# A change to a kernel

A Trainium2 kernel in raw Bass for eight cores. Each change is traced through the code before it is run; then its result is given, and at the end why.

## The inputs

From the reference program:

~~~python
kernel_name = 'mk_macaron_d2_jaxref_r4_1ac6cd'
~~~

The reference program's inputs, by name, type and shape, before any split over the cores:

~~~text
L0_attn_x: float32 [2, 2048, 256]
L0_attn_norm1_w: float32 [256]
L0_attn_norm2_w: float32 [256]
L0_attn_in_proj_w: float32 [1280, 256]
L0_attn_out_proj_w: float32 [256, 256]
L0_attn_fc_w: float32 [1024, 256]
L0_attn_proj_w: float32 [256, 1024]
L0_ffn_gamma: float32 [256]
L0_ffn_beta: float32 [256]
L0_ffn_w_q: float32 [2048, 256]
L0_ffn_keys: float32 [8, 64, 2, 128]
L0_ffn_key_in: float32 [4096, 256]
L0_ffn_key_out: float32 [4096, 256]
L1_attn_wq: float32 [16, 256, 16]
L1_attn_bq: float32 [16, 1, 16]
L1_attn_wk: float32 [16, 256, 16]
L1_attn_bk: float32 [16, 1, 16]
L1_attn_wv: float32 [16, 256, 16]
L1_attn_bv: float32 [16, 1, 16]
L1_attn_wo: float32 [256, 256]
L1_attn_bo: float32 [256]
L1_ffn_gate_W: float32 [256, 8]
L1_ffn_gate_b: float32 [8]
L1_ffn_expert_W: float32 [8, 256, 256]
L1_ffn_expert_b: float32 [8, 256]
~~~

## The kernel

This version passes the check below. Parts that the changes do not touch are left out, as marked.

~~~python
from contextlib import ExitStack
import numpy as np
import concourse.bass as bass
from concourse import mybir
F32 = mybir.dt.float32
F16 = mybir.dt.float16
BF16 = mybir.dt.bfloat16
U32 = mybir.dt.uint32
U16 = mybir.dt.uint16
ALU = mybir.AluOpType
ACT = mybir.ActivationFunctionType
AX_X = mybir.AxisListType.X
P = 128
D = 256
DH = D // P
LN_EPS = 1e-5
def wait_count(eng, sem, count):
    if count > 0:
        eng.wait_ge(sem, count)
# ... lines 20 to 23 left out
class Chip:
# ... lines 25 to 34 left out
    def sb(self, name, shape, dt=F32):
        return self.stack.enter_context(self.nc.sbuf_tensor(f"{self.name}_{name}", shape, dt))
    def ps(self, name, shape, dt=F32):
        return self.stack.enter_context(self.nc.psum_tensor(f"{self.name}_{name}", shape, dt))
    def sem(self, name):
        self.sems.append(self.nc.alloc_semaphore(name=f"{self.name}_{name}"))
        return self.sems[-1]
# ... lines 42 to 53 left out
def row_statistics(c, st, NT, mean, rstd, var_eps=None, x=None, x_in=None):
    Q = NT // 4
    w = [c.sb(f"rows_w{i}", [P, NT]) for i in range(4)]
# ... lines 57 to 61 left out
    def statistics(dve):
        for t in range(NT if x_in is not None else 0):
# ... lines 64 to 67 left out
        m0, v0, m1, v1 = (st[:, 0:NT, k] for k in (1, 2, 4, 5))
        dve.tensor_tensor(w[0][:], m0, m1, ALU.add)
        dve.tensor_tensor(w[1][:], m0, m1, ALU.subtract)
# ... lines 71 to 97 left out
def peer_ffn(nc, name, x, st, ident, ident16, NALL, NT, w, yT_dram, keys_dram, x_in=None):
    gamma, beta, w_q, keysT, key_inT, key_out = w
    H, K, NK, KD = 8, 8, 64, 128
    NE = NK * NK
    NJ = NE // P
    JG = 4
    NG = NJ // JG
    HK = H * K
    S = 2 * H * NK
    HM = P // 4
    MQ = P // 2 // NG
    WS = 4096.0
    KS = 64.0
    PS = 16.0
    RING = 4
    LAG = 3
    LEAD = 4
    with Chip(nc, name) as c:
        SPLIT_KEYS = x_in is not None
        keyin = c.sb("keyin", [P, 2, DH * NE], F16)
        keyout = c.sb("keyout", [P, 2, NJ * D], F16)
        wcp = c.sb("wcp", [P, 2, DH, S], F16)
        shift = c.sb("shift", [P, S], F16)
        shift_rows = c.sb("shift_rows", [P, P], F16)
        RT = LEAD + 1
        yTp = c.sb("yTp", [P, RT, 2, DH, P], F16)
        y_in = [c.sem(f"y_in{k}") for k in range(RT)]
        def load_y(sp, u):
            sp.dma_start(yTp[:, u % RT].rearrange("p q h n -> p (q h n)"), yT_dram[u, :, :]).then_inc(y_in[u % RT], 16)
# ... lines 127 to 132 left out
        KEYS = tuple((buf, which, part) for which, buf in enumerate((keyin, keyout)) for part in range(2))
        with Chip(nc, name + "a") as a:
# ... lines 135 to 141 left out
            yTh = a.sb("yTh", [P, RY, 2, DH, 2, P], F16)
            wc = a.sb("wc", [P, DH, S])
            shift_wide, shift_high = a.sb("shift_wide", [P, S]), a.sb("shift_high", [P, S], F16)
# ... lines 145 to 152 left out
            psT = a.ps("psT", [P, RY, 512])
            psW = a.ps("psW", [P, 2, 512])
# ... lines 155 to 165 left out
            KEPT = NT // 2
# ... lines 167 to 184 left out
            with nc.Block() as block:
# ... lines 186 to 205 left out
                def key_rest(dve, i):
                    dve.wait_ge(key_high, i + 1)
                    dve.scalar_tensor_tensor(out=piece_of(keyin, 1, i), in0=raw[:, i % RAW, :], scalar=KS,
                                             in1=piece_of(keyin, 0, i), op0=ALU.mult, op1=ALU.subtract
                                             ).then_inc(keys_low, 1)
                @block.gpsimd
                def _(pool):
# ... lines 213 to 215 left out
                    for i in range(PAIRS):
                        if i < KEPT:
                            pool.wait_ge(yT_ready, i + 1)
                            pool.tensor_tensor(yTh[:, i % RY, 1], yT[:, i % RY], yTh[:, i % RY, 0], ALU.subtract
                                               ).then_inc(y_low, 1)
                @block.vector
                def _(dve):
                    statistics(dve)
                    def y_pair(i, k):
                        wait_count(dve, transposed, i - RY + 1)
                        for a in range(2):
                            t = 2 * i + a
                            ins = dve.tensor_scalar(y[:, i % RY, a, :], tile_of(x, t), mean[:, one(t)], rstd[:, one(t)],
                                                    ALU.subtract, ALU.mult)
# ... lines 230 to 259 left out
                    dve.tensor_tensor(xbias[:], gb[:, 1, :], rt[:], ALU.subtract)
                    dve.tensor_scalar(xscale[:], xscale[:], KS, None, ALU.mult)
# ... lines 262 to 264 left out
                    for h in range(DH):
                        dve.wait_ge(scaled_high, h + 1)
                        dve.scalar_tensor_tensor(out=wcp[:, 1, h, :], in0=wc[:, h, :], scalar=xscale[:, h:h + 1],
                                                 in1=wcp[:, 0, h, :], op0=ALU.mult, op1=ALU.subtract)
                    dve.wait_ge(shift_copied, 2)
                    dve.tensor_tensor(shift[:], shift_wide[:], shift_high[:], ALU.subtract)
# ... lines 271 to 306 left out
                def _(act):
                    root(act)
                    def yT_pair(i, k):
# ... lines 310 to 313 left out
                        if i < KEPT:
                            act.activation(yTh[:, i % RY, 0].rearrange("p h a n -> p (h a n)"), psT[:, i % RY, :], ACT.Copy)
                        act.activation(yT[:, i % RY].rearrange("p h a n -> p (h a n)"), psT[:, i % RY, :], ACT.Copy
                                       ).then_inc(yT_ready, 1)
                        if SPLIT_KEYS:
                            act.wait_ge(keys_in[i % RAW], 16 * (i // RAW + 1))
                            act.activation(piece_of(keyin, 0, i), raw[:, i % RAW, :], ACT.Copy, scale=KS
# ... lines 321 to 323 left out
                    for n, pairs in enumerate(FOLDS):
                        pairs_of(act, FOLDS[n - 1] if n else 2, pairs, yT_pair)
                        act.wait_ge(folded, n + 1)
                        act.activation(wc[:, n // 2, (n % 2) * 512:(n % 2 + 1) * 512], psW[:, n % 2, :],
                                       ACT.Copy).then_inc(fold_copied, 1)
# ... lines 329 to 332 left out
                    for h in range(DH):
                        act.activation(wcp[:, 0, h, :], wc[:, h, :], ACT.Identity, scale=xscale[:, h:h + 1]
                                       ).then_inc(scaled_high, 1)
                    for n in range(2):
                        act.wait_ge(shift_done, n + 1)
                        act.activation(shift_high[:, n * 512:(n + 1) * 512], psW[:, n, :], ACT.Copy, scale=KS)
                        act.activation(shift_wide[:, n * 512:(n + 1) * 512], psW[:, n, :], ACT.Copy, scale=KS
                                       ).then_inc(shift_copied, 1)
        with Chip(nc, name + "b") as b:
# ... lines 342 to 344 left out
            topf = b.sb("topf", [P, K, 2 * H], F16)
            pairs = b.sb("pairs", [P, H * K * K])
            pair = pairs[:].rearrange("p (h a b) -> p h a b", h=H, a=K)
            hot = pairs[:].bitcast(F16).rearrange("p (k n) -> p k n", k=K)
# ... lines 349 to 351 left out
            ixy = b.sb("ixy", [P, 2, HK], F16)
            upper = b.sb("upper", [P, 2, HK], F16)
# ... lines 354 to 359 left out
            cat = b.sb("cat", [P, NC, 2, HK], F16)
            catT = b.sb("catT", [P, 2, NC, P // 2], F16)
            iota8 = b.sb("iota8", [P, K, 2 * HK], U16)
            MI = 4
            MB = HM // MI
            iota64 = b.sb("iota64", [P, NK, MI], F16)
            left = b.sb("left", [P, 2, MB, P, MI], F16)
            right = b.sb("right", [P, 2, 2, MB, 2 * NJ, MI], F16)
# ... lines 368 to 377 stand in the diff
            expo_ready, ex_ready, cat_ready, cat_turned, catT_ready = (
                b.sem(n) for n in ("expo_ready", "ex_ready", "cat_ready", "cat_turned", "catT_ready"))
# ... lines 380 to 386 stand in the diff
            SPLITS = {(-LEAD, NG - 1): 4, (1 - LEAD, 0): 2, (1 - LEAD, 1): 2, (1 - LEAD, 2): 2,
                      (2 - LEAD, 0): 3, (2 - LEAD, 1): 3}
            assert sum(SPLITS.values()) == PIECES and JG * P == PIECE
            def splits(t, g):
                first = sum(n for at, n in SPLITS.items() if at < (t, g))
                return range(first, first + SPLITS.get((t, g), 0) if SPLIT_KEYS else first)
            def run(eng, step):
                for t in range(-LEAD, NT):
# ... lines 395 to 400 stand in the diff
                    pool.iota(iota8[:], [[1, K], [0, 2 * HK]], base=0, channel_multiplier=0)
                    pool.iota(iota64[:], [[1, NK], [0, MI]], base=0, channel_multiplier=0,
                              allow_small_or_imprecise_dtypes=True).then_inc(consts, 1)
                    def step(t, i, k=None):
                        for g in range(NG):
                            for i in splits(t, g):
                                pool.wait_ge(out_high, i + 1)
                                pool.tensor_tensor(piece_of(keyout, 1, i), G[:, i % RING, :], piece_of(keyout, 0, i),
                                                   ALU.subtract).then_inc(out_low, 1)
                    run(pool, step)
                @block.sync
                def _(sp):
                    def load_out_keys(i):
                        wait_count(sp, out_low, i - RING + 1)
                        src = key_out.rearrange("(c j) d -> c (j d)", j=NJ)
                        sp.dma_start(G[:, i % RING, :], src[:, i * PIECE:(i + 1) * PIECE]).then_inc(out_in[i % RING], 16)
                    def step(t, i, k=None):
                        k = t % 2 if k is None else k
                        u = t + LEAD
                        if has(u) and u >= LEAD:
                            wait_count(sp, o_done, NG * (u - RT + 1))
# ... lines 422 to 434 left out
                def _(pe):
                    PASSES = ((0, 0), (0, 1), (1, 0))
                    def experts(t, g, k, i):
                        if g == 0:
# ... lines 439 to 453 stand in the diff
                            pe.wait_ge(out_low, PIECES)
                        if g == 0:
                            wait_count(pe, x_added, t - 1)
                        for j in range(JG):
                            jj = g * JG + j
                            for n, (gp, kp) in enumerate(PASSES):
                                mm = pe.matmul(psX[:, k, 0:D], GP[:, g % RING, gp, j * P:(j + 1) * P],
                                               keyout[:, kp, jj * D:(jj + 1) * D],
                                               start=(jj == 0 and n == 0), stop=(jj == NJ - 1 and n == 2))
                        mm.then_inc(prod_used, 1)
                    def build(u, q):
                        h = q // (NG // 2)
                        pe.wait_ge(factors_ready, 2 * u + h + 1)
                        wait_count(pe, A_ready, NG * u + q - 1)
                        for n in range(MQ):
                            mb, mi = divmod((q * MQ + n) % HM, MI)
# ... lines 470 to 473 left out
                    def similarities(u, s):
                        pe.wait_ge(y_in[u % RT], 16 * (u // RT + 1))
                        wait_count(pe, sim_copied, 2 * u + s)
                        cols = slice(s * 512, (s + 1) * 512)
                        for h in range(DH):
                            for n, (wp, yp) in enumerate(PASSES):
                                pe.matmul(psS[:], yTp[:, u % RT, yp, h, :], wcp[:, wp, h, cols],
                                          start=(h == 0 and n == 0), stop=False)
                        pe.matmul(psS[:], shift_rows[:], shift[:, cols], start=False, stop=True).then_inc(sims_done, 1)
                    def turn(u):
                        pe.wait_ge(cat_ready, u + 1)
                        wait_count(pe, catT_ready, u)
                        for n in range(NC):
                            mm = pe.transpose(psI[:, n * P:(n + 1) * P], cat[:, n, :, :].rearrange("p s n -> p (s n)"),
                                              ident16[:])
                        mm.then_inc(cat_turned, 1)
                    def step(t, i, k=None):
                        k = t % 2 if k is None else k
                        for g in range(NG):
                            if has(t):
                                experts(t, g, k, i)
                            if g == 1 and has(t + 2):
                                turn(t + 2)
                            if has(t + 1):
                                build(t + 1, g)
                            if g >= LAG and has(t):
                                combine(t, g - LAG, k)
                            if g < LAG and has(t - 1):
# ... lines 502 to 508 stand in the diff
                def _(act):
                    def split_high(t, g):
                        for i in splits(t, g):
                            act.wait_ge(out_in[i % RING], 16 * (i // RING + 1))
                            act.activation(piece_of(keyout, 0, i), G[:, i % RING, :], ACT.Copy, scale=KS)
                            act.activation(G[:, i % RING, :], G[:, i % RING, :], ACT.Copy, scale=KS).then_inc(out_high, 1)
# ... lines 515 to 537 stand in the diff
                                wait_count(act, factors_ready, 2 * v - 2)
                                for s in range(2):
                                    src = psI[64 * s:64 * s + 64, 0:NC * P].rearrange("p (n s m) -> p n s m", n=NC, s=2)
                                    ins = act.activation(catT[64 * s:64 * s + 64, k, :, :], src[:, :, s, :], ACT.Copy)
                                ins.then_inc(catT_ready, 1)
                            if has(t + 1):
                                act.wait_ge(built, NG * (t + 1) + g + 1)
                                wait_count(act, prod_ready, NG * t)
                                dst = A[:, 1 - k, :, :].rearrange("p j (s m) -> p j s m", s=2)[:, :, :, g * MQ:(g + 1) * MQ]
                                src = psA[:, g % 2, :].rearrange("p (m s j) -> p j s m", s=2, j=NJ)
                                act.activation(dst, src, ACT.Copy, scale=PS / WS).then_inc(A_ready, 1)
                            if g == 6 and has(t + 3):
                                act.wait_ge(expo_ready, t + 4)
                                act.activation(ex[:], expo[:], ACT.Exp, scale=1 / KS).then_inc(ex_ready, 1)
                            if g in (4, 6) and has(u):
                                half = g // 6
                                act.wait_ge(sims_done, 2 * u + half + 1)
                                wait_count(act, sim_used, u)
# ... lines 556 to 561 stand in the diff
                    def product(t, g, k):
# ... lines 563 to 575 stand in the diff
                        def row(n):
                            return catT[:, k, n, ms].rearrange("p (b i) -> p b i", i=MI).unsqueeze(2).broadcast_to([P, MB, NK, MI])
                        if stage == 0:
                            dve.wait_ge(catT_ready, u + 1)
                            wait_count(dve, built, NG * (u - 1) + (NG // 2) * (h + 1))
# ... lines 581 to 590 left out
                    def picks(u, g):
# ... lines 592 to 608 left out
                        elif g == 3:
                            dve.drain()
                            dve.tensor_tensor(expo[:], best[:], best[:, 0:1, :].broadcast_to([P, K, H]),
                                              ALU.subtract).then_inc(expo_ready, 1)
# ... lines 613 to 625 left out
                        elif g == 6:
# ... lines 627 to 633 left out
                            dve.tensor_scalar(upper[:, 1, :], ixy[:, 1, :], float(NJ), 1.0, ALU.is_ge, ALU.subtract)
                        else:
# ... lines 636 to 648 left out
                                op0=ALU.mult, op1=ALU.mult)
                            weighted(wt[:].rearrange("p (k h) -> p k h", h=H))
                            for n in range(2):
                                weighted(cat[:, 3, n, :].rearrange("p (k h) -> p k h", h=H))
                            dve.tensor_scalar(cat[:, 1, :, :], cat[:, 0, :, :], -float(NK), None, ALU.add)
                            dve.drain()
                            dve.tensor_tensor(cat[:, 4, :, :], twice(wt[:]), cat[:, 3, :, :], ALU.subtract
                                              ).then_inc(cat_ready, 1)
                    def add_x(t, k):
                        dve.wait_ge(prod_used, NG * t + NG)
                        xt = tile_of(x, t)
                        dve.scalar_tensor_tensor(out=xt, in0=psX[:, k, 0:D], scalar=0.5 / (PS * KS), in1=xt,
                                                 op0=ALU.mult, op1=ALU.add).then_inc(x_added, 1)
                    def row_stats(t):
                        dve.bn_stats(st[:, t, :], x[:, t, :])
                    def step(t, i, k=None):
                        k = t % 2 if k is None else k
                        for g in range(NG):
                            if g == LAG + 1 and has(t - 1):
                                add_x(t - 1, 1 - k)
                            if g == 3 and has(t + 1):
                                factors(t + 1, 1, 3, 1 - k)
                            if g == 7 and has(t + 2):
                                factors(t + 2, 0, 3, k)
                            if has(t):
                                product(t, g, k)
                            if g < 3 and has(t + 1):
                                factors(t + 1, 1, g, 1 - k)
                            if 4 <= g < 7 and has(t + 2):
                                factors(t + 2, 0, g - 4, k)
                            if g == LAG + 2 and (has(t - 1) or has(t + 3)):
                                dve.drain()
                                if has(t - 1):
# ... lines 682 to 694 stand in the diff
def moe_ffn(nc, name, x, st, ident, NT, w, tokens=None, x_stored=None):
    gate_w, gate_b, expert_w, expert_b = w
    E, KTOP = 8, 2
    SCORE_EPS, W_MIN = 1e-4, 0.1
    KS = 512.0
    PASSES = ((0, 0), (0, 1), (1, 0))
    GT = 4
    NGR = NT // GT
    DUOS = 2 * E // 2
    with Chip(nc, name) as c:
        mean, rstd = c.sb("mean", [P, NT]), c.sb("rstd", [P, NT])
        ew = c.sb("ew", [P, DH, E * D])
        ewp = c.sb("ewp", [P, 2, DH, E * D], F16)
# ... lines 708 to 714 left out
        yTp = c.sb("yTp", [P, 2, 2, GT, DH, P], F16)
# ... lines 716 to 727 left out
        psY = c.ps("psY", [P, 2, 2, 512])
        psT = c.ps("psT", [P, 512])
        psL = c.ps("psL", [P, 512])
        psG = c.ps("psG", [P, 512])
        psB = c.ps("psB", [P, 512])
        w_in, consts = c.sem("w_in"), c.sem("consts")
        y_ready, turned, turn_copied = c.sem("y_ready"), c.sem("turned"), c.sem("turn_copied")
        w_high, w_split, parts_ready = c.sem("w_high"), c.sem("w_split"), c.sem("parts_ready")
# ... lines 736 to 745 left out
        def has(n):
            return 0 <= n < NGR
# ... lines 748 to 760 left out
        _, statistics, root = row_statistics(c, st, NT, mean, rstd)
        with nc.Block() as block:
            @block.gpsimd
            def _(pool):
                pool.iota(iota[:], [[1, E]], base=0, channel_multiplier=0).then_inc(consts, 1)
                def step(n, k):
                    for half in range(2 if has(n + 1) else 0):
                        pool.wait_ge(turn_copied, turns_before(n + 1) + half + 1)
                        tiles = slice(2 * half, 2 * half + 2)
                        pool.tensor_tensor(yTp[:, 1 - k, 1, tiles, :, :], yT[:, 1 - k, tiles, :, :],
                                           yTp[:, 1 - k, 0, tiles, :, :], ALU.subtract).then_inc(parts_ready, 1)
# ... lines 772 to 784 left out
            def _(pe):
# ... lines 786 to 822 left out
                def duo(n, u, k):
# ... lines 824 to 826 left out
                    if ep == 0:
                        pe.wait_ge(parts_ready, 2 * n + tp + 1)
                    wait_count(pe, duo_used, DUOS * n + u - 1)
                    for a in range(2):
                        for h in range(DH):
                            for q, (yp, wp) in enumerate(PASSES):
                                mm = pe.matmul(psY[:, u % 2, a, :], yTp[:, k, yp, 2 * tp + a, h, :],
# ... lines 834 to 852 left out
            def _(act):
                root(act)
                def copy_tiles(n, half, k):
                    act.wait_ge(turned, turns_before(n) + half + 1)
                    tiles = slice(2 * half, 2 * half + 2)
                    act.activation(yT[:, k, tiles, :, :].rearrange("p a h n -> p (a h n)"), psT[:], ACT.Copy)
                    act.activation(yTp[:, k, 0, tiles, :, :].rearrange("p a h n -> p (a h n)"), psT[:], ACT.Copy
                                   ).then_inc(turn_copied, 1)
                def copy_comb(n):
                    act.wait_ge(turned, turns_of_comb(n) + 1)
                    wait_count(act, bias_done, 2 * n)
                    act.activation(combT[:].rearrange("e a n -> e (a n)"), psT[0:E, :], ACT.Copy
                                   ).then_inc(turn_copied, 1)
                def step(n, k):
# ... lines 867 to 869 left out
                    if n == -1:
                        act.wait_ge(w_in, 16 * (3 + DH))
                        for h in range(DH):
                            act.activation(ewp[:, 0, h, :], ew[:, h, :], ACT.Copy, scale=KS).then_inc(w_high, 1)
# ... lines 874 to 883 left out
            def _(dve):
                statistics(dve)
                def normalise(n):
                    wait_count(dve, turned, turns_before(n - 1) + 2 if n > 0 else 0)
                    for a in range(GT):
                        t = GT * n + a
                        ins = dve.tensor_scalar(y[:, a, :], tile_of(x, t), mean[:, one(t)], rstd[:, one(t)],
                                                ALU.subtract, ALU.mult)
                    ins.then_inc(y_ready, 1)
                def route_scores(n):
# ... lines 894 to 898 left out
                    dve.tensor_tensor(diff[:], score[:], big[:].unsqueeze(2).broadcast_to([P, GT, E]), ALU.subtract
                                      ).then_inc(diff_ready, 1)
                def route_weights(n, k, piece):
# ... lines 902 to 917 left out
                    else:
# ... lines 919 to 923 left out
                        dve.tensor_scalar(prob[:], prob[:], W_MIN, 0.5 / KTOP / KS, ALU.max, ALU.mult)
# ... lines 925 to 931 left out
                def combine(n, u, k):
                    ep, tp = u % (E // 2), u // (E // 2)
                    for q in range(2):
                        e = 2 * ep + q
                        dve.drain()
                        if q == 0:
                            dve.wait_ge(duo_done, DUOS * n + u + 1)
                        for a in range(2):
                            ta = 2 * tp + a
                            xt = tile_of(x, GT * n + ta)
                            ins = dve.scalar_tensor_tensor(out=xt, in0=psY[:, u % 2, a, q * D:(q + 1) * D],
                                                           scalar=comb[:, k, ta, e:e + 1], in1=xt,
                                                           op0=ALU.mult, op1=ALU.add)
                    ins.then_inc(duo_used, 1)
                def add_bias(n, half):
# ... lines 947 to 949 left out
                    xt = x[:, t:t + 2, :].rearrange("p a n -> p (a n)")
                    dve.tensor_tensor(xt, psB[:], xt, ALU.add).then_inc(bias_added, 1)
                dve.wait_ge(consts, 1)
                def step(n, k):
                    if n == -1:
                        normalise(0)
                        for h in range(DH):
                            dve.wait_ge(w_high, h + 1)
                            dve.scalar_tensor_tensor(out=ewp[:, 1, h, :], in0=ew[:, h, :], scalar=KS, in1=ewp[:, 0, h, :],
                                                     op0=ALU.mult, op1=ALU.subtract).then_inc(w_split, 1)
                        dve.tensor_scalar(eb[:], eb[:], KS, None, ALU.mult).then_inc(w_split, 1)
                    for u in range(DUOS):
                        if has(n):
                            combine(n, u, k)
# ... lines 964 to 986 left out
def recurrent_block(nc, name, x, st, ident, NT, SEQ, w):
# ... lines 988 to 992 left out
    NS = NT // GT
# ... lines 994 to 997 left out
    KS = 512.0
# ... lines 999 to 1001 left out
    with Chip(nc, name) as c:
        mean, rstd, var_eps = c.sb("mean", [P, NT]), c.sb("rstd", [P, NT]), c.sb("var_eps", [P, NT])
# ... lines 1004 to 1011 left out
        wip = c.sb("wip", [P, 2, DH, PARTS * D], F16)
        wfp = c.sb("wfp", [P, 2, DH, F], F16)
        wpp = c.sb("wpp", [P, 2, MF, D], F16)
        n1, n2 = c.sb("n1", [P, DH]), c.sb("n2", [P, DH])
        scale1 = c.sb("scale1", [P, NT])
        t1, t2, t3 = c.sb("t1", [P, NT]), c.sb("t2", [P, NT]), c.sb("t3", [P, NT])
# ... lines 1018 to 1023 left out
        h1p = c.sb("h1p", [P, 2, DH, SEG], F16)
# ... lines 1025 to 1037 left out
        h2p = c.sb("h2p", [P, 2, DH, SEG], F16)
        hidp = c.sb("hidp", [P, 2, MF, SEG], F16)
        PR = 3
        psR = c.ps("psR", [P, PR, 512])
        psT = c.ps("psT", [P, 512])
        psX = c.ps("psX", [P, 2, 512])
        psM = c.ps("psM", [P, 2, 512])
# ... lines 1045 to 1059 left out
        def before(n, uses):
            return sum(uses(e) for e in range(-2, n))
        def proj_base(n):
            return before(n, lambda e: TILES_P * runs(e + 1) + MF * runs(e - 1) + DH * runs(e))
# ... lines 1064 to 1067 left out
        def turns_h1(n):
            return before(n, lambda e: 2 * runs(e - 1) + 2 * runs(e + 2))
# ... lines 1070 to 1079 left out
        _, statistics, root = row_statistics(c, st, NT, mean, rstd, var_eps)
        with nc.Block() as block:
            @block.gpsimd
            def _(pool):
# ... lines 1084 to 1100 left out
                def low_turned(src, parts, base, done):
                    for half in range(2):
                        cols = slice(2 * half * P, 2 * (half + 1) * P)
                        pool.wait_ge(turn_copied, base + half + 1)
                        pool.tensor_tensor(parts[:, 1, :, cols], src[:, :, cols], parts[:, 0, :, cols], ALU.subtract
                                           ).then_inc(done, 1)
                def step(n, k):
                    if runs(n + 2):
                        low_turned(h1T, h1p, turns_h1(n), h1_parts)
                    if runs(n - 1):
                        low_turned(h2T, h2p, turns_h2(n), h2_parts)
                        for m in range(MF):
                            pool.wait_ge(hid_high, MF * (n - 1) + m + 1)
                            pool.tensor_tensor(hidp[:, 1, m, :], hid[:, m, :], hidp[:, 0, m, :], ALU.subtract
# ... lines 1115 to 1120 left out
            def _(pe):
# ... lines 1122 to 1143 left out
                def step(n, k):
                    if runs(n - 1):
                        pe.wait_ge(mixed_ready, n)
                        wait_count(pe, x1_ready, n - 1)
                        for t in range(GT):
                            for hh in range(DH):
                                mm = pe.matmul(psX[:, t // 2, (t % 2) * D:(t % 2 + 1) * D],
# ... lines 1151 to 1153 left out
                    if runs(n + 1):
# ... lines 1155 to 1157 left out
                        for m in range(TILES_P):
                            at = proj_base(n) + m
                            wait_count(pe, emptied, at - PR + 1)
                            for hh in range(DH):
                                for e, (wpart, hpart) in enumerate(PASSES):
                                    mm = pe.matmul(psR[:, at % PR, :], wip[:, wpart, hh, m * P:(m + 1) * P],
# ... lines 1164 to 1169 left out
                    if runs(n):
                        pe.wait_ge(qq_ready, n + 1)
                        for hh in range(DH):
                            at = rms_base(n) + hh
                            wait_count(pe, emptied, at - PR + 1)
                            pe.matmul(psR[:, at % PR, :], heads[:], qq[:, hh, :], start=True, stop=True
# ... lines 1176 to 1186 left out
                    if runs(n - 1):
# ... lines 1188 to 1190 left out
                        for m in range(MF):
                            at = fc_base(n) + m
                            wait_count(pe, emptied, at - PR + 1)
                            for hh in range(DH):
                                for e, (wpart, hpart) in enumerate(PASSES):
                                    mm = pe.matmul(psR[:, at % PR, :], wfp[:, wpart, hh, m * P:(m + 1) * P],
# ... lines 1197 to 1201 left out
            def _(act):
# ... lines 1203 to 1206 left out
                def copy_turned(dst, parts, base, half):
# ... lines 1208 to 1210 left out
                    act.activation(dst[:, :, cols], src, ACT.Copy)
                    act.activation(parts[:, 0, :, cols], src, ACT.Copy).then_inc(turn_copied, 1)
                def mean_square(n):
# ... lines 1214 to 1219 left out
                    act.activation(root2[:], ms[:], ACT.Sqrt, bias=r_eps[:], scale=1.0 / D).then_inc(root2_ready, 1)
                def hid_parts_high(n, m):
                    act.wait_ge(emptied, fc_base(n) + m + 1)
                    act.activation(hidp[:, 0, m, :], hid[:, m, :], ACT.Copy).then_inc(hid_high, 1)
                def step(n, k):
                    if runs(n + 1):
                        wait_count(act, mixed_ready, n)
                        for m in range(TILES_P):
# ... lines 1228 to 1233 left out
                            if part in "qv":
                                ins = act.activation(dst, src, ACT.Copy, scale=1 / KS)
# ... lines 1236 to 1254 left out
                    if runs(n - 1):
# ... lines 1256 to 1260 left out
                        for m in range(MF):
                            act.wait_ge(filled, fc_base(n) + m + 1)
                            act.activation(hid[:, m, :], psR[:, (fc_base(n) + m) % PR, :], ACT.Silu, scale=1 / KS).then_inc(emptied, 1)
# ... lines 1264 to 1266 left out
                    if n in (-2, -1):
                        for e, (w, parts) in enumerate(SPLIT):
                            if (e == 0) == (n == -2):
                                act.wait_ge(w_scaled, min(e + 1, 2))
                                act.activation(parts[:, 0, :, :], w, ACT.Copy, scale=KS).then_inc(w_high, 1)
                run(act, step)
            @block.vector
            def _(dve):
# ... lines 1275 to 1394 left out
                def split_rest(e):
                    w, parts = SPLIT[e]
                    dve.wait_ge(w_high, e + 1)
                    dve.scalar_tensor_tensor(out=parts[:, 1, :, :], in0=w, scalar=KS, in1=parts[:, 0, :, :],
                                             op0=ALU.mult, op1=ALU.subtract).then_inc(weights_ready, 1)
# ... lines 1400 to 1426 left out
def attention(nc, name, x, st, ident, identb, NB, NOWN, w, q_dram, k_dram, max_dram):
    wqk, bqk, wv, bv, woT, bo = w
    NH, HD = 16, 16
    NT = NB + NOWN
# ... lines 1431 to 1438 left out
    SCALE = float(1.0 / np.sqrt(HD))
    KB = 4
# ... lines 1441 to 1443 left out
    NG = NT // GT
    NGK = NB // GT
    HEADS_M = P // HD
    assert NB == KB * ST and SQ == 512 and GT * P == 512
    with Chip(nc, name) as c:
        vaug = c.sb("vaug", [P, NH, NB, HD + 1])
        att = c.sb("att", [P, NH, ST, HD])
        with Chip(nc, name + "a") as a:
# ... lines 1452 to 1474 left out
            with nc.Block() as block:
# ... lines 1476 to 1479 left out
                def _(sp):
                    loads(sp)
                    for g in range(NG):
                        sp.wait_ge(split_ready, g + 1)
                        dst, at = (k_dram, g * 512) if g < NGK else (q_dram, 0)
# ... lines 1485 to 1489 left out
                    for k in range(2):
                        sp.wait_ge(stored[k], 16 * 3 * DH * len(range(k, NG, 2)))
# ... lines 1492 to 1580 left out
        LEAD = 2
        RQ = LEAD + 3
        RP = 4
        with Chip(nc, name + "b") as u_:
# ... lines 1585 to 1599 left out
            psO = u_.ps("psO", [P, 512])
# ... lines 1601 to 1606 left out
            LAG = 2
# ... lines 1608 to 1618 left out
            with nc.Block() as block:
# ... lines 1620 to 1651 left out
                def _(pe):
# ... lines 1653 to 1662 left out
                    def by_key(n, t, kb):
                        at = NB * n + KB * t + kb
                        if t == 0 and kb == 0:
                            pe.wait_ge(m_in, 16 * (n + 1))
                        wait_count(pe, exp_ready, at - 2)
# ... lines 1668 to 1708 left out
                def _(act):
                    for n in steps:
                        for t in range(ST):
                            if runs(n):
                                wait_count(act, pv_done, ST * n + t - RP + 1)
                                for kb in range(KB):
                                    at = NB * n + KB * t + kb
                                    act.wait_ge(keys_done, at + 1)
                                    act.activation(pt[:, (ST * n + t) % RP, kb, :], psE[:, at % 3, :], ACT.Exp,
                                                   scale=SCALE).then_inc(exp_ready, 1)
                            if t == 1 and runs(n - 1):
                                act.wait_ge(pv_done, ST * n)
                                wait_count(act, o_turned, n - 1)
                                act.activation(oS[:], psO[:], ACT.Copy).then_inc(o_copied, 1)
                @block.vector
                def _(dve):
                    dve.wait_ge(consts, 1)
                    part_of = lambda j: mcat[:, j * ST:(j + 1) * ST]
                    def maxima(v):
# ... lines 1728 to 1738 left out
                        dve.tensor_tensor(part_of(2), mr[:], part_of(1), ALU.subtract).then_inc(m_ready, 1)
# ... lines 1740 to 1765 left out
        with Chip(nc, name + "c") as o:
# ... lines 1767 to 1773 left out
            with nc.Block() as block:
# ... lines 1775 to 1779 left out
                def _(dve):
# ... lines 1781 to 1787 left out
                    for t in range(ST):
                        dve.wait_ge(projected, t + 1)
                        xt = x[:, NB + t, :]
                        dve.tensor_tensor(xt, psY[:, t % 2, 0:D], xt, ALU.add).then_inc(added, 1)
# ... lines 1792 to 1859 left out
def build(nc, a, out, q_dram, k_dram, max_dram, yT_dram, keys_dram):
    tokens = out.rearrange("(t p) d -> p t d", p=P)
    x_in = a["x"].rearrange("(t p) d -> p t d", p=P)
    NALL, NB, NOWN = x_in.shape[1], SEQ // P, tokens.shape[1]
# ... lines 1864 to 1867 left out
    with Chip(nc, "all") as c:
        x, st = c.sb("x", [P, NALL, D]), c.sb("st", [P, NALL, 6])
        ident, ident16, identb = c.sb("ident", [P, P]), c.sb("ident16", [P, P], F16), c.sb("identb", [P, P], BF16)
# ... lines 1871 to 1880 left out
def kernel(L0_attn_x, L0_attn_norm1_w, L0_attn_norm2_w, L0_attn_in_proj_w, L0_attn_out_proj_w, L0_attn_fc_w,
# ... lines 1882 to 1899 left out
    B, S, _ = L0_attn_x.shape
# ... lines 1901 to 1903 left out
    for core in range(CORES):
# ... lines 1905 to 1913 left out
    q_dram = nc.dram_tensor("q_scratch", (16, 3, D // 16, own), BF16, kind="Internal").ap()
    k_dram = nc.dram_tensor("k_scratch", (16, 3, D // 16, S), BF16, kind="Internal").ap()
# ... lines 1916 to 1921 left out
~~~

## The check

Each version is built for the chip and then run in the instruction-level simulator with its race detector on. The run must end, and the outputs must be finite and agree with the reference within bounds. A version can fail by a data race, a semaphore race, a deadlock, NaN or inf, wrong values, a read of memory that it has not written, or a refusal by the build. The simulator fills memory that was never written with NaN and refuses most reads of bytes that still belong to an earlier tile.

## Change 1, to the kernel above

~~~diff
--- before.py
+++ after.py
@@ -368,10 +368,12 @@
             A = b.sb("A", [P, 2, NJ, P])
             G = b.sb("G", [P, RING, JG * P])
             GP = b.sb("GP", [P, RING, 2, JG * P], F16)
-            psO = b.ps("psO", [P, 2, 512])
+            neg_ident = b.sb("neg_ident", [P, P], F16)
+            BANKS = 3
+            psO = b.ps("psO", [P, BANKS, 512])
             psA = b.ps("psA", [P, 2, 512])
             psS = b.ps("psS", [P, 512])
-            psX = b.ps("psX", [P, 2, 512])
+            psX = b.ps("psX", [P, 2, D])
             psI = b.ps("psI", [P, 1024], F16)
             sims_done, sim_copied, sim_used = (
                 b.sem(n) for n in ("sims_done", "sim_copied", "sim_used"))
@@ -380,7 +382,8 @@
             factors_ready, built, A_ready = b.sem("factors_ready"), b.sem("built"), b.sem("A_ready")
             o_done, gelu_done, prod_ready, prod_used, x_added = (
                 b.sem(n) for n in ("o_done", "gelu_done", "prod_ready", "prod_used", "x_added"))
-            high_ready, parts_ready = b.sem("high_ready"), b.sem("parts_ready")
+            high_ready, rest_ready, parts_ready = b.sem("high_ready"), b.sem("rest_ready"), b.sem("parts_ready")
+            neg_ready = b.sem("neg_ready")
             consts = b.sem("consts")
             out_in = [b.sem(f"out_in{k}") for k in range(RING)]
             out_high, out_low = b.sem("out_high"), b.sem("out_low")
@@ -395,6 +398,10 @@
                     step(t, t // 2)
             def has(t):
                 return 0 <= t < NT
+            def bank(t, g):
+                return psO[:, (NG * t + g) % BANKS, :]
+            def before(t, g, back):
+                return divmod(NG * t + g - back, NG)
             with nc.Block() as block:
                 @block.gpsimd
                 def _(pool):
@@ -439,15 +446,21 @@
                             pe.wait_ge(y_in[t % RT], 16 * (t // RT + 1))
                         if t == 0 and g == 0 and not SPLIT_KEYS:
                             pe.wait_ge(keys_there, 16 * len(KEYS))
-                        wait_count(pe, gelu_done, NG * t + g - 1)
+                        wait_count(pe, parts_ready, NG * t + g + 1 - BANKS)
                         for j in range(JG):
                             for h in range(DH):
                                 at = h * NE + (g * JG + j) * P
                                 for n, (kp, yp) in enumerate(PASSES):
-                                    mm = pe.matmul(psO[:, g % 2, j * P:(j + 1) * P], keyin[:, kp, at:at + P],
-                                                   yTp[:, t % RT, yp, h, :], start=(h == 0 and n == 0),
-                                                   stop=(h == DH - 1 and n == 2))
+                                    mm = pe.matmul(bank(t, g)[:, j * P:(j + 1) * P], keyin[:, kp, at:at + P],
+                                                   yTp[:, t % RT, yp, h, :], start=(j == 0 and h == 0 and n == 0),
+                                                   stop=False, skip_group_check=True)
                         mm.then_inc(o_done, 1)
+                    def subtract(t, g):
+                        if t == 0 and g == 0:
+                            pe.wait_ge(neg_ready, 1)
+                        pe.wait_ge(high_ready, NG * t + g + 1)
+                        pe.matmul(bank(t, g), neg_ident[:], GP[:, g % RING, 0, :], start=False, stop=True,
+                                  skip_group_check=True).then_inc(rest_ready, 1)
                     def combine(t, g, k):
                         pe.wait_ge(parts_ready, NG * t + g + 1)
                         if t == 0 and g == 0 and SPLIT_KEYS:
@@ -502,7 +515,10 @@
                                 combine(t - 1, NG - LAG + g, 1 - k)
                             if g in (3, 5) and has(t + LEAD):
                                 similarities(t + LEAD, g // 5)
+                            if has(before(t, g, 1)[0]):
+                                subtract(*before(t, g, 1))
                     run(pe, step)
+                    subtract(NT - 1, NG - 1)
                     for g in range(NG - LAG, NG):
                         combine(NT - 1, g, 1)
                 @block.scalar
@@ -515,23 +531,26 @@
                     def high(t, g):
                         act.wait_ge(prod_ready, NG * t + g + 1)
                         wait_count(act, prod_used, NG * t + g - RING + 1)
-                        act.activation(GP[:, g % RING, 0, :], G[:, g % RING, :], ACT.Copy).then_inc(high_ready, 1)
+                        act.activation(GP[:, g % RING, 0, :], bank(t, g), ACT.Copy).then_inc(high_ready, 1)
+                    def low(t, g):
+                        act.wait_ge(rest_ready, NG * t + g + 1)
+                        act.activation(GP[:, g % RING, 1, :], bank(t, g), ACT.Copy).then_inc(parts_ready, 1)
                     def step(t, i, k=None):
                         k = t % 2 if k is None else k
                         u = t + LEAD
                         for g in range(NG):
                             split_high(t, g)
+                            if has(before(t, g, 2)[0]):
+                                low(*before(t, g, 2))
                             if t == 0 and g == 0 and SPLIT_KEYS:
                                 act.wait_ge(out_low, PIECES)
                             if has(t):
                                 act.wait_ge(o_done, NG * t + g + 1)
-                                wait_count(act, parts_ready, NG * t + g - RING + 1)
-                                act.activation(G[:, g % RING, :], psO[:, g % 2, :], ACT.Gelu, scale=1 / KS
+                                wait_count(act, prod_ready, NG * t + g - RING + 1)
+                                act.activation(G[:, g % RING, :], bank(t, g), ACT.Gelu, scale=1 / KS
                                                ).then_inc(gelu_done, 1)
-                            if g > 0 and has(t):
-                                high(t, g - 1)
-                            if g == 0 and has(t - 1):
-                                high(t - 1, NG - 1)
+                            if has(before(t, g, 1)[0]):
+                                high(*before(t, g, 1))
                             if g == 2 and has(t + 2):
                                 v = t + 2
                                 act.wait_ge(cat_turned, v + 1)
@@ -556,6 +575,8 @@
                                 act.activation(sim[:, half * 512:(half + 1) * 512], psS[:], ACT.Copy).then_inc(sim_copied, 1)
                     run(act, step)
                     high(NT - 1, NG - 1)
+                    low(NT - 1, NG - 2)
+                    low(NT - 1, NG - 1)
                 @block.vector
                 def _(dve):
                     flat = lambda ap: ap.rearrange("p h k -> p (h k)")
@@ -563,13 +584,9 @@
                         dve.wait_ge(gelu_done, NG * t + g + 1)
                         if g == 0:
                             dve.wait_ge(A_ready, NG * t + NG)
-                        dve.tensor_tensor(G[:, g % RING, :], G[:, g % RING, :],
+                        dve.tensor_tensor(bank(t, g), G[:, g % RING, :],
                                           A[:, k, g * JG:(g + 1) * JG, :].rearrange("p j n -> p (j n)"),
                                           ALU.mult).then_inc(prod_ready, 1)
-                    def low(t, g):
-                        dve.wait_ge(high_ready, NG * t + g + 1)
-                        dve.tensor_tensor(GP[:, g % RING, 1, :], G[:, g % RING, :], GP[:, g % RING, 0, :], ALU.subtract
-                                          ).then_inc(parts_ready, 1)
                     def factors(u, h, stage, k):
                         ms = slice(h * HM, (h + 1) * HM)
                         count = iota64[:].unsqueeze(1).broadcast_to([P, MB, NK, MI])
@@ -682,13 +699,9 @@
                                     row_stats(t - 1)
                             if has(t + 3):
                                 picks(t + 3, g)
-                            if g > 0 and has(t):
-                                low(t, g - 1)
-                            if g == 0 and has(t - 1):
-                                low(t - 1, NG - 1)
+                    dve.tensor_scalar(neg_ident[:], ident16[:], -1.0, None, ALU.mult).then_inc(neg_ready, 1)
                     dve.wait_ge(consts, 1)
                     run(dve, step)
-                    low(NT - 1, NG - 1)
                     add_x(NT - 1, 1)
                     dve.drain()
                     row_stats(NT - 1)
~~~

### Trace

1. The diff, in order.
 - SBUF gains `neg_ident` (fp16). `psO` goes from 2 to 3 banks; `psX` shrinks from `[P, 2, 512]` to `[P, 2, D]`.
 - Semaphores `rest_ready` and `neg_ready` are added.
 - Helpers `bank(t, g)` (slot modulo 3) and `before` are added.
 - `experts` waits on `parts_ready`, writes `bank(t, g)`, and starts only at `j == 0`. `subtract` is new on PE.
 - PE calls `subtract` one slot back, with one call after the run.
 - ACT: `high` reads PSUM, `low` moves here two slots back, and the Gelu wait becomes `prod_ready`. Tails are added.
 - DVE: `product` writes PSUM, its `low` and the tail call go, and `neg_ident` is made.

2. PSUM space. `psO` takes 3 banks, `psA` 2, `psS` 1. `psX` is 2 * 256 * 4 = 2048 B = 1 bank, and `psI` is 1024 * 2 = 2048 B = 1 bank. The sum is 8 of 8, so it fits. SBUF grows by 256 B per partition. One consequence stays open: both halves of `psX` now share one bank.

3. Written bits in `bank(t, g)`. Does dropping `start` for j = 1..3 leave stale sums? The first matmul, at j = 0, clears the whole bank's bits. Columns 128..511 then have clear bits, so their first matmul overwrites and the next five add. After the group all 512 columns have set bits. The Trainium skill's PSUM page says that VectorE writes do not change the bits, so the DVE product keeps them set. `subtract` with `start=False` adds the negative of the high part onto it. The identity times fp16 values is exact, so the bank holds product minus high. Values hold.

4. Slot reuse in `psO`. Let i = 8t + g. `experts` at i waits `parts_ready >= i - 2`, which is `low(i - 3)` done.
 - i = 0..2: no wait, the banks are fresh.
 - i = 3: waits for 1, meaning `low(0)` has read bank 0.
 - i = 11: waits for 9, meaning `low(8)` has read bank 2, and 11 % 3 = 2.
 
 Inside one slot the chain is `o_done`, Gelu read, `gelu_done`, DVE write, `prod_ready`, ACT high read, `high_ready`, PE write, `rest_ready`, ACT low read, `parts_ready`. Every pair of engines on this bank is separated.

5. G and GP rings. Gelu at i overwrites G slot i % 4, last read by product(i - 4). The wait `prod_ready >= i - 3` covers it. `high(i)` waits `prod_used >= i - 3`, so combine(i - 4) has read both GP parts. `low(i)` follows `high(i)` on ACT, so the same wait covers its write. `subtract(i - 4)` precedes combine(i - 4) on PE, and PE matmuls complete in order. Before t = 0, G serves key loading, and the kept `act.wait_ge(out_low, PIECES)` separates the uses.

6. Can the four queues cycle? Take i = 11.
 - PE runs experts(11), needing `low(8)` from ACT slot 10. `low(8)` needs subtract(8), the end of PE slot 9.
 - PE combine(8) needs the same count of 9.
 - At the end of slot 11, `subtract(10)` needs `high(10)`. ACT reaches that after `low(9)` (PE slot 10) and Gelu(11) (PE slot 11, issued already).
 - `high(10)` waits for product(10) and `prod_used >= 7`; combine(6) ran in PE slot 9.
 
 ACT's turn, build and similarity waits in a slot come after `high`, and the PE work they need is no later than that slot. The first trip has `before(0, 0, 1)` = (-1, 7), so `has` rejects it. At the tail PE runs subtract(last) and then combines 5, 6, 7. ACT runs high(last), low(6), low(7). No cycle appears.

7. Operands. `product` reads two SBUF tensors and writes fp32 PSUM from DVE, which is allowed. ACT reads PSUM into fp16 SBUF, allowed. `subtract` has a 128-column stationary operand and a 512-column fp32 output, exactly one bank. `neg_ident` is written by DVE before its loop, and PE waits `neg_ready` once. The removed DVE `low` took away one `high_ready` wait on DVE; its read of the high part moved to PE's `subtract`, and its write of the low part moved to ACT. Some interiors of `picks` and `factors` are left out, so hidden reliance on that spacing cannot be judged.

8. Return to `psX`. Who touches the shared bank, and what separates them? PE writes `psX[:, k, 0:D]` in combine. DVE reads `psX[:, k, 0:D]` in `add_x`. Take t = 1, k = 1.
 - PE slot 10 (g = 2): combine(0, 7) ends and `prod_used` = 8.
 - PE slot 11 (g = 3): combine(1, 0) writes half 1. Its waits are `parts_ready >= 9` and `wait_count(pe, x_added, t - 1)`, a count of 0, so nothing.
 - DVE slot 12 (g == LAG + 1): `add_x(0, 0)` reads half 0, with the wait `prod_used >= 8` only.
 
 Does `parts_ready >= 9` imply that `add_x(0)` has ended? It follows from product(8), in DVE slot 8, while `add_x(0)` comes after product(11). It does not. Does the read wait for combine(1, 0) or (1, 1)? A count of 8 excludes both. So the DVE read and the PE write are unordered.

9. Do the halves matter? The bytes are disjoint: columns 0..255 against 256..511. Before, stride 512 put them in separate banks, and the wait `t - 1` guarded only reuse of the same half. The Trainium skill's PSUM page states that TensorE writing while VectorE reads the same bank and quadrant is a collision even at disjoint columns, and that guarding must go by bank. Both accesses cover all 128 partitions.

10. A middle trip, t = 4: combine(4, 0) waits `x_added >= 3`, which is add_x(2), while add_x(3) comes in DVE slot 36, beside PE combine(4, 0) and (4, 1). The same gap opens for every t from 1 to NT - 1. The last `add_x(NT - 1, 1)` waits for all combines and is clean. The start at combine(t, 0) clears bits over the bank, but combine(t - 1, 7) is already done and the data stays, so the sums are unharmed.

11. Weighing. The ring rotation, written bits, counts and tails hold. The one fault is the bank now shared by `psX` halves, accessed by PE and DVE with no order between them, and on the ordinary schedule the two come close in time. The forecast is a PSUM bank conflict, first possible at t = 1. The remaining doubt is whether the detector judges by bank or by bytes.

Verdict before the run: it fails with a data race (chance of passing: 22 in 100).

### Result

The version failed with a data race.

~~~text
PsumBankConflict: PSUM bank conflict (core 0): DVE READ(peer0b_psX) and the earlier PE WRITE(peer0b_psX) both use PSUM bank 6, partitions 0-31, and nothing orders them: the earlier instruction is PE instruction #976 and engine DVE is only synchronized with PE instructions through #888.
Prior Instruction I-1837 :  PE Matmult out=[dt.float32@peer0b_psX_set+256:[[512, 128], [1, 256]]] in=[dt.float16@peer0_keyout_set+1792:[[16384, 128], [1, 256]], dt.float16@peer0b_GP_set+1920:[[4096, 128], [1, 128]]] start_tensor_calc=False stop_tensor_calc=False tile_size=(128, 128) tile_position=(0, 0)  update:S[peer0b_prod_used]++1
Current Instruction I-20269 : DVE TensorScalarPtr wait:S[peer0b_prod_used]>=8 out=[dt.float32@all_x_set:[[8192, 128], [1, 256]]] in=[dt.float32@peer0b_psX_set:[[512, 128], [1, 256]], 0.00048828125, dt.float32@all_x_set:[[8192, 128], [1, 256]]] op0=AluOpType.mult reverse0=False op1=AluOpType.add reverse1=False apply_transpose=False is_tensor_scalar_addr=False is_scalar_tensor_tensor=True is_tensor_tensor_scan=False negate_second_output=False  update:S[peer0b_x_added]++1
~~~

## Trying a fix

Step 8 found it: the PE write at `psX` +256, `keyout` +1792, is the last matmul of `combine(1, 1)`; the DVE read, waiting `prod_used` >= 8, is `add_x(0, 0)`. PSUM is full, so the shared bank needs `combine(t, 0)` to wait for `x_added` of t.

~~~diff
--- before.py
+++ after.py
@@ -467,5 +467,5 @@
                             pe.wait_ge(out_low, PIECES)
                         if g == 0:
-                            wait_count(pe, x_added, t - 1)
+                            wait_count(pe, x_added, t)
                         for j in range(JG):
                             jj = g * JG + j
~~~

`combine(t, 0)` now follows `add_x(t - 1)`, which itself follows `combine(t - 1, 7)`, so the bank alternates strictly. The new risk is a cycle. `add_x(t - 1)` opens DVE slot g = 4 and needs only products up to (t, 3); `experts(t, 3)` precedes `combine(t, 0)` on PE, and Gelu(t, 3) needs no later `subtract` than (t, 1). No cycle appears. Later values and left-out DVE spacing remain a small doubt. Chance of passing: 87 in 100.

The patched version passed the check.

The pass confirms that the wait orders the `psX` accesses without a deadlock in the simulator, and that no second fault stood behind the first; the patched version was not run on a chip. The patch cures the fault and keeps the whole change. It gives up the overlap of `combine(t, 0)` with `add_x(t - 1)`. Two `psX` banks would keep that overlap, but would take back the third `psO` bank. The forecast's "needs only products up to (t, 3)" leaves out that `add_x(t - 1)` also waits for `prod_used`, and follows the `factors` and `picks` calls of DVE slot g = 3.

## Why change 1 failed

The rule that decides stands in the Trainium skill's PSUM page and in the message: two engines on one bank and quadrant need an order, disjoint columns or not.

Before the change, each half of `psX` was 512 fp32 columns wide and so had its own bank. The wait for `t - 1` then had to guard only the reuse of the same half, two tiles later.

A chip would be harmed where the accesses overlap: the page measured a collision error and wrong read data for TensorE writes against VectorE reads.

The trace in hindsight. The forecast was right, and by the real cause: steps 8 and 9 decide and hold. The result settles the doubt in step 11 whether the detector judges by bank or by bytes: by bank.

Step 10 holds too: the same gap opens for every t from 1 to NT - 1, and the one edited wait closes it for all of them. Step 7 left the insides of `picks` and `factors` open, as left-out lines; the patched version passed with them as they stand. That pass also bears out, in the simulator, the ring, the written bits and the absence of a cycle argued in steps 3 to 6.

To carry over. When a PSUM tile's slots are packed from separate banks into one, recheck every wait that guarded only reuse of the same slot: two engines on different slots of that bank, in the same quadrant, now need an order of their own, as PE writing one half and DVE reading the other do here.
